# A change to a kernel

A Trainium2 kernel in raw Bass for eight cores. Each change is traced through the code before it is run; then its result is given, and at the end why.

## The inputs

From the reference program:

~~~python
kernel_name = 'mk_prb_d1_jaxref_1024_b3e958'
def setup_inputs(seed: int = 0):
    np.random.seed(seed)
    _w = jnp.asarray
    def _L0_attn_setup():
        import jax, jax.numpy as jnp
        import numpy as np
        EMBED_DIM = 1024
        NUM_HEADS = 16
        HEAD_DIM = EMBED_DIM // NUM_HEADS
        key = jax.random.key(seed)
        k1, k2, k3 = jax.random.split(key, 3)
        B, S, E = (2, 2048, EMBED_DIM)
        x = jax.random.normal(k1, (B, S, E), dtype=jnp.float32)
        w_qkv = jax.random.normal(k2, (3 * E, E), dtype=jnp.float32) * (1.0 / np.sqrt(E))
        w_out = jax.random.normal(k3, (E, E), dtype=jnp.float32) * (1.0 / np.sqrt(E))
        return {'x': x, 'w_qkv': w_qkv, 'w_out': w_out}
    _L0_attn_in = _L0_attn_setup()
    def _L0_ffn_setup():
        import jax, jax.numpy as jnp
        import numpy as np
        B, S, D, H, E, K = (4, 2048, 1024, 4096, 4, 2)
        key = jax.random.key(seed)
        ks = jax.random.split(key, 7)
        s1 = 1.0 / np.sqrt(D)
        s2 = 1.0 / np.sqrt(H)
        return {'x': jax.random.normal(ks[0], (B, S, D), jnp.float32), 'w1': jax.random.uniform(ks[1], (E, D, H), jnp.float32, -s1, s1), 'b1': jax.random.uniform(ks[2], (E, H), jnp.float32, -s1, s1), 'w2': jax.random.uniform(ks[3], (E, H, D), jnp.float32, -s2, s2), 'b2': jax.random.uniform(ks[4], (E, D), jnp.float32, -s2, s2), 'wr': jax.random.uniform(ks[5], (D, E), jnp.float32, -s1, s1), 'br': jax.random.uniform(ks[6], (E,), jnp.float32, -s1, s1)}
    _L0_ffn_in = _L0_ffn_setup()
    _d = {
        "L0_attn_x": _L0_attn_in["x"],
        "L0_attn_w_qkv": _L0_attn_in["w_qkv"],
        "L0_attn_w_out": _L0_attn_in["w_out"],
        "L0_ffn_w1": _L0_ffn_in["w1"],
        "L0_ffn_b1": _L0_ffn_in["b1"],
        "L0_ffn_w2": _L0_ffn_in["w2"],
        "L0_ffn_b2": _L0_ffn_in["b2"],
        "L0_ffn_wr": _L0_ffn_in["wr"],
        "L0_ffn_br": _L0_ffn_in["br"],
    }
    _x0 = _d["L0_attn_x"]
    _d["L0_attn_x"] = jax.random.normal(jax.random.fold_in(jax.random.key(seed), 1), (8, 2048, 1024), dtype=_x0.dtype)
    del _x0
    return _d
~~~

## The kernel

This version passes the check below. Parts that the changes do not touch are left out, as marked.

~~~python
import contextlib
import numpy as np
import concourse.bass as bass
import concourse.mybir as mybir
from concourse.bass_utils import run_bass_kernel_spmd
F32 = mybir.dt.float32
BF16 = mybir.dt.bfloat16
I32 = mybir.dt.int32
AF = mybir.ActivationFunctionType
ALU = mybir.AluOpType
AX = mybir.AxisListType
S = 2048
D = 1024
NE = 4
HID = 4096
NTS = 16
NDC = 8
NPAIR = 8
PITCH = 1152
FULL = 1024
CAP = 1088
ENGINES = ("sync", "gpsimd", "tensor", "vector", "scalar")
class _Plan:
    def __init__(self):
        self.blocks = [{e: [] for e in ENGINES}]
        self.conds = {}
    def brk(self, cond=None):
        self.blocks.append({e: [] for e in ENGINES})
        if cond is not None:
            self.conds[len(self.blocks) - 1] = cond
    def emit(self, eng, fn):
        self.blocks[-1][eng].append(fn)
    def choose(self, cond, arms):
        def two(e, eng, a, b):
            with e.If(cond(eng)):
                for f in a:
                    f(e)
            if b:
                with e.Else():
                    for f in b:
                        f(e)
        for eng in ENGINES:
            a, b = arms[0][eng], arms[1][eng]
            self.emit(eng, lambda e, eng=eng, a=a, b=b: two(e, eng, a, b))
    def run(self, nc):
        for k, blk_ops in enumerate(self.blocks):
            if not any(blk_ops[e] for e in ENGINES):
                continue
            cond = self.conds.get(k)
            def body(e, ops):
                if cond is None:
                    for f in ops:
                        f(e)
                else:
                    with e.If(cond(e)):
                        for f in ops:
                            f(e)
# ... lines 58 to 63 left out
def build_nc():
    nc = bass.Bass("TRN2", target_bir_lowering=False)
    x_h = nc.dram_tensor("x", [S, D], F32, kind="ExternalInput")
    wqk_h = nc.dram_tensor("wqk", [NPAIR, 128, 2048], F32, kind="ExternalInput")
    wv_h = nc.dram_tensor("wv", [2, 128, 4096], F32, kind="ExternalInput")
    wo_h = nc.dram_tensor("wo", [128, 8192], F32, kind="ExternalInput")
    w1_h = nc.dram_tensor("w1", [NE, D, HID], F32, kind="ExternalInput")
    b1_h = nc.dram_tensor("b1", [NE, HID], F32, kind="ExternalInput")
    w2_h = nc.dram_tensor("w2", [NE, HID, D], F32, kind="ExternalInput")
    b2_h = nc.dram_tensor("b2", [NE, D], F32, kind="ExternalInput")
    wr_h = nc.dram_tensor("wrt", [NE, D], F32, kind="ExternalInput")
    br_h = nc.dram_tensor("br", [NE], F32, kind="ExternalInput")
    y_h = nc.dram_tensor("y", [S, D], F32, kind="ExternalOutput")
    xn_h = nc.dram_tensor("xn_tm", [S, D], BF16, kind="Internal")
    base = (nc.sbuf_base + 31) // 32 * 32
    def at(name, shape, dt, off):
        return nc.alloc_sbuf_tensor_at(name, shape, dt, offset=base + off)
    top = [0]
    def small(name, shape, dt=F32):
        size = 2 if dt == BF16 else 4
        for s in shape[1:]:
            size *= s
        t = at(name, shape, dt, top[0])
        top[0] += (size + 31) // 32 * 32
        return t
    ident = small("ident", [128, 128])
    tri = small("tri", [128, 128])
    onesq = small("onesq", [128, 128])
    b1_sb = small("b1_sb", [128, 128])
    hfake = small("hfake", [128, 128], BF16)
    identb = small("identb", [128, 128], BF16)
    tri_bf = small("tri_bf", [128, 128], BF16)
    onz = small("onz", [128, 64], BF16)
    sel = small("sel", [128, 32])
    lowt = small("lowt", [128, 16])
    ceps = small("ceps", [128, 1])
    cneg8 = small("cneg8", [128, 1])
    c0125 = small("c0125", [128, 1])
    cneg1 = small("cneg1", [128, 1])
    cm05 = small("cm05", [128, 1])
    br_bc = small("br_bc", [128, 4])
    bst = small("bst", [128, 48])
    mv = small("mv", [128, 32])
    std_a = small("std_a", [128, 16])
    r_a = small("r_a", [128, 16])
    nmr_a = small("nmr_a", [128, 16])
    lraw = small("lraw", [128, 128])
    lgt = small("lgt", [128, 64])
    m1a = small("m1a", [128, 16])
    b1st = at("b1st", [32, 512], F32, top[0])
    cmpa = small("cmpa", [128, 256])
    cmpb = small("cmpb", [128, 256])
    cnt = small("cnt", [128, 64])
    mask2 = small("mask2", [128, 64])
    exa = small("exa", [128, 64])
    g2a = small("g2a", [128, 64])
    Sa = small("Sa", [128, 16])
    rSa = small("rSa", [128, 16])
    agate = small("agate", [128, 64])
    iot_i = at("iot_i", [128, 128], I32, top[0])
    coef = small("coef", [128, 128])
    tid_i = small("tid_i", [128, 16], I32)
    tid_f = small("tid_f", [128, 16])
    cumA = small("cumA", [128, 64])
    cumB = small("cumB", [128, 64])
    totf = small("totf", [128, 64])
    spf = small("spf", [128, 64])
    nef = small("nef", [128, 4])
    nmxf = small("nmxf", [128, 1])
    nmxi = small("nmxi", [128, 1], I32)
    nei = small("nei", [128, 4], I32)
    gateh = small("gateh", [128, 4])
    idx2 = small("idx2", [128, 2], I32)
    unf = small("unf", [128, 64])
    posf = small("posf", [128, 64])
    iotb = small("iotb", [128, 128], BF16)
    posi = small("posi", [128, 64], I32)
    hib = small("hib", [128, 64], BF16)
    lob = small("lob", [128, 64], BF16)
    g1b = small("g1b", [128, 64], BF16)
    g2b = small("g2b", [128, 64], BF16)
    g3b = small("g3b", [128, 64], BF16)
    idx_sb = small("idx_sb", [128, 64], I32)
    gate_sb = small("gate_sb", [128, 64])
    SMALL = 14080
    assert top[0] <= SMALL, top[0]
    o_xn, o_v, o_g, o_qk = SMALL, SMALL + 32768, SMALL + 65536, SMALL + 81920
    o_p = o_qk + 16384
    o_cat = o_p + 24576
    o_wv = o_cat + 32768
    o_wp = o_wv + 16384
    o_xg = o_wp + 8192
    xn_fm = at("xn_fm", [128, NDC * S], BF16, o_xn)
    v_sb = at("v_sb", [128, NTS * D], BF16, o_v)
    q_sb = [at(f"q{i}", [128, S], BF16, o_qk + 8192 * i) for i in range(2)]
    k_sb = [at(f"k{i}", [128, S], BF16, o_qk + 4096 + 8192 * i) for i in range(2)]
    p_sb = [at(f"p{i}", [128, 1024], BF16, o_g + 2048 * i) for i in range(4)]
    usb = [at(f"usb{i}", [128, 1024], F32, o_g + 8192 + 4096 * i) for i in range(2)]
    coefT = at("coefT", [128, S], BF16, o_p + 20480)
    cat = at("cat", [128, NPAIR * S], BF16, o_cat)
    wv = [at(f"wv{i}", [128, 4096], BF16, o_wv + 8192 * i) for i in range(2)]
    wo = at("wo_sb", [128, 8192], BF16, o_wv)
    wp = [at(f"wp{i}", [128, 2048], BF16, o_wp + 4096 * i) for i in range(2)]
    wr_bc = at("wr_bc", [128, 4096], F32, o_xg)
    junk = at("junk", [128, 1024], BF16, o_xg + 16384)
    ohB = at("ohB", [128, 64 * 80], BF16, o_xg)
    ohA = [at(f"ohA{i}", [128, 2048], BF16, o_xg + 10240 + 4096 * i) for i in range(2)]
    xt_off = [o_wv + 8192 + 4096 * t for t in range(2)] + [o_qk + 8192 + 4096 * t for t in range(2)] + \
        [o_p + 4096 * t for t in range(2, 6)] + [o_p + 4096 * t for t in range(2)] + \
        [o_cat + 4096 * t for t in range(2, 8)]
    xt = [at(f"xt{t}", [128, 2048], F32, xt_off[t]) if t % 2 == 0 else None for t in range(NTS)]
    xr = [at(f"xr{i}", [128, 1024], F32, o) for i, o in
          enumerate((o_wp, o_wp + 4096, o_p + 16384))]
    w1b = [at(f"w1b{i}", [128, 4096], BF16, o_xn + 8192 * i) for i in range(4)]
    h_sb = at("h_sb", [128, 16 * PITCH], BF16, o_v)
    gacc = at("gacc", [128, 1024], F32, o_v + 36864)
    c8 = at("c8", [8, 1024], F32, o_p + 16384)
    cst = at("cst", [128, 1024], BF16, o_wp + 6144)
    dst4 = [at(f"dst{i}", [128, 1024], F32, o_cat + 36864 + 4096 * i) for i in range(4)]
    gw = at("gw", [128, 4096], BF16, o_v + 40960)
    w2b = [at(f"w2b{i}", [128, 4096], BF16, o_qk + 8192 * i) for i in range(4)]
    yacc = at("yacc", [128, 9 * 1024], F32, o_cat)
    xg = at("xg", [128, 8 * PITCH], BF16, o_xg)
    xstA = [at(f"xstA{i}", [128, 1024], BF16, o_p + 8192 + 2048 * i) for i in range(4)]
    xstB = [at(f"xstB{i}", [128, 1024], BF16, o_cat + 36864 + 2048 * i) for i in range(9)]
    assert o_xg + 18432 <= nc.sbuf_top - base, (o_xg + 18432, nc.sbuf_top - base)
    def xtile(ts):
        return xt[ts - ts % 2][:, (ts % 2) * 1024:(ts % 2 + 1) * 1024]
    P01 = nc.alloc_psum_tensor("P01", [128, 1024], F32)
    P23 = nc.alloc_psum_tensor("P23", [128, 1024], F32)
    P45 = nc.alloc_psum_tensor("P45", [128, 1024], F32)
    P67 = nc.alloc_psum_tensor("P67", [128, 1024], F32)
    SB = [P01, P23]
    FB = [P67[:, 0:512], P67[:, 512:1024]]
    ctx = contextlib.ExitStack()
    names = ["SX", "SWR", "SWO", "SWRB", "SB2", "ST", "SV", "SS", "SG", "SXT", "SGW"]
    for pre, n in (("SXD", 8), ("SWV", 2), ("SWQ", 2), ("SXR", 3), ("SY", 3), ("SA", 2),
                   ("SGA", 9), ("SWA", 4), ("SWB", 4), ("SCD", 4), ("SAH", 4), ("SAL", 2), ("SXN", 4)):
        names += [f"{pre}{i}" for i in range(n)]
    sem = {n: ctx.enter_context(nc.semaphore(n)) for n in names}
    C = {n: 0 for n in sem}
    P = _Plan()
    def W(eng, s, v):
        if v > 0:
            P.emit(eng, lambda e, s=s, v=v: e.wait_ge(sem[s], v))
    def I(eng, s, fn, n=1):
        if n >= 16 and C[s] > 0:
            W(eng, s, C[s])
        C[s] += n
        v = C[s]
        P.emit(eng, lambda e, fn=fn, s=s, n=n: fn(e).then_inc(sem[s], n))
        return v
    def E(eng, fn):
        P.emit(eng, fn)
    def VD(fn):
        E("vector", fn)
        E("vector", lambda v: v.drain())
# ... lines 221 to 232 left out
    def load_wqk(hp):
        v_wq[hp] = I("gpsimd", f"SWQ{hp % 2}", lambda g: g.dma_start(wp[hp % 2][:], wqk_h.ap()[hp]), 16)
    def load_wv(i):
        I("gpsimd", f"SWV{i}", lambda g: g.dma_start(wv[i][:], wv_h.ap()[i]), 16)
# ... lines 237 to 250 left out
    def _consts2(g):
# ... lines 252 to 261 left out
        g.tensor_copy(iotb[:], iot_i[:])
        for e_ in range(NE):
            g.memset(sel[:, e_ * 8 + e_:e_ * 8 + e_ + 1], 1.0 / 32.0)
        g.affine_select(out=tri[:], in_=tri[:], compare_op=ALU.is_gt, fill=0.0,
# ... lines 266 to 278 left out
    def bias_columns():
        W("tensor", "SX", v_b1)
        v_t = 0
        for e_ in range(NE):
            v_t = I("tensor", "ST", lambda t, e_=e_: t.transpose(
                P45[0:128, e_ * 32:(e_ + 1) * 32], b1st[0:32, e_ * 128:(e_ + 1) * 128], ident[0:32, 0:32]))
        W("scalar", "ST", v_t)
        return I("scalar", "SS", lambda s: s.activation(b1_sb[:], P45[:, 0:128], AF.Identity))
# ... lines 287 to 295 left out
    mv3 = mv[:].rearrange("p (t c) -> p t c", c=2)
    def group(key, pre, mms, evict):
        def gen():
            b = bank_i[0] % 2
            bank_i[0] += 1
            W("tensor", *guard[b])
            for s, v in pre():
                W("tensor", s, v)
            for i, fn in enumerate(mms):
                f = lambda t, fn=fn: fn(t, FB[b])
                if i + 1 < len(mms):
                    E("tensor", f)
                else:
                    guard[b] = evict(FB[b], I("tensor", "ST", f))
                    done.add(key)
                yield
        return gen()
    def qk_group(hp, tt, isq, eng="vector"):
# ... lines 314 to 316 left out
        def pre():
            return [(f"SWQ{hp % 2}", v_wq[hp])] + [xn_ev[ts] for ts in range(tt * 4, tt * 4 + 4)]
        mms = [lambda t, bank, dc=dc: t.matmul(
            bank, w[:, dc * 256 + o:dc * 256 + o + 128],
            xn_fm[:, dc * S + tt * 512:dc * S + (tt + 1) * 512],
            start=(dc == 0), stop=(dc == NDC - 1)) for dc in range(NDC)]
        def evict(bank, v):
            W("vector", "ST", v)
            if hp == 1 and tt == 0:
                E("vector", lambda d: d.drain())
            e = I("vector", "SV", lambda d: d.tensor_copy(dst[:, tt * 512:(tt + 1) * 512], bank))
            (q_ev if isq else k_ev)[(hp, tt)] = ("SV", e)
            return ("SV", e)
        return group(("q" if isq else "k", hp, tt), pre, mms, evict)
    def v_group(half, ts, on_act):
        def pre():
            return [(f"SWV{half}", 16), xn_ev[ts]]
        mms = [lambda t, bank, dc=dc: t.matmul(
            bank, xn_fm[:, dc * S + ts * 128:dc * S + (ts + 1) * 128],
            wv[half][:, dc * 512:(dc + 1) * 512],
            start=(dc == 0), stop=(dc == NDC - 1)) for dc in range(NDC)]
        def evict(bank, v):
            dst, src = v_sb[:, ts * D + half * 512:ts * D + (half + 1) * 512], bank
            if on_act:
                W("scalar", "ST", v)
                r = ("SS", I("scalar", "SS", lambda s: s.activation(dst, src, AF.Identity)))
            else:
                W("vector", "ST", v)
                r = ("SV", I("vector", "SV", lambda d: d.tensor_copy(dst, src)))
            v_ev[(half, ts)] = r
            return r
        return group(("v", half, ts), pre, mms, evict)
    def run_all(g):
        for _ in g:
            pass
    def logit(ts, k, half):
        if (ts, k, half) == (3, 0, 0):
            W("vector", "SWRB", v_wr)
            W("vector", "SWR", C["SWR"])
            W("vector", "SG", v_c2)
        if half == 0:
            E("vector", lambda v: v.drain())
        E("vector", lambda v: v.scalar_tensor_tensor(
            junk[:, half * 512:(half + 1) * 512], xtile(ts)[:, half * 512:(half + 1) * 512], mv[:, 2 * ts:2 * ts + 1],
            wr_bc[:, k * 1024 + half * 512:k * 1024 + (half + 1) * 512],
            ALU.subtract, ALU.mult,
            accum_out=lraw[:, half * 64 + ts * 4 + k:half * 64 + ts * 4 + k + 1]))
# ... lines 364 to 391 left out
    def norm_rows(ts, v_nm):
        W("scalar", "SS", v_nm)
        if ts >= 4:
            W("scalar", "ST", v_tr[ts - 4])
            W("scalar", f"SXN{ts % 4}", C[f"SXN{ts % 4}"])
        v_xn[ts] = I("scalar", "SS", lambda s: s.activation(
            xnb[ts % 4][:], xtile(ts), AF.Identity, bias=nmr_a[:, ts:ts + 1], scale=r_a[:, ts:ts + 1]))
        W("gpsimd", "SS", v_xn[ts])
        I("gpsimd", f"SXN{ts % 4}", lambda e: e.dma_start(
            xn_h.ap()[ts * 128:(ts + 1) * 128, :], xnb[ts % 4][:]), 16)
    def transpose_in(ts):
        tb = SB[ts % 2]
        W("tensor", "SS", v_xn[ts])
        W("tensor", *trg[ts % 2])
        for dc in range(NDC):
            fn = (lambda t, dc=dc: t.matmul(
                tb[:, dc * 128:(dc + 1) * 128], xnb[ts % 4][:, dc * 128:(dc + 1) * 128],
                identb[:], start=True, stop=True))
            if dc < NDC - 1:
                E("tensor", fn)
            else:
                v_tr[ts] = I("tensor", "ST", fn)
    def transpose_out(ts):
        eng = "vector" if ts % 2 == 0 else "scalar"
        W(eng, "ST", v_tr[ts])
        dst = bass.AP(xn_fm, ts * 128, [[NDC * S, 128], [S, NDC], [1, 128]])
        src = SB[ts % 2][:].rearrange("p (c t) -> p c t", t=128)
        if ts % 2 == 0:
            xn_ev[ts] = ("SV", I("vector", "SV", lambda v: v.tensor_copy(dst, src)))
        else:
            xn_ev[ts] = ("SS", I("scalar", "SS", lambda s: s.activation(dst, src, AF.Identity)))
        trg[ts % 2] = xn_ev[ts]
    v_nm = norm_stats(0)
    for j in range(9):
# ... lines 426 to 435 left out
        if 2 <= j < 8:
            for ts in (2 * j - 4, 2 * j - 3):
                run_all(v_group(0, ts, True))
            if j % 2 == 1 and j < 7:
                run_all(qk_group(0, (j - 3) // 2, False))
                run_all(qk_group(0, (j - 3) // 2, True))
        if j < 8:
# ... lines 443 to 458 left out
    def geom(i):
        hp, qt, kb = steps[i]
        jd = max(kb - 4 * qt, 0)
        blocks = [(kb, 128 * jd, 512 - 128 * jd, 0)]
        if jd == 2:
            blocks.append((kb + 1, 384, 128, 256))
        return hp, qt, kb, blocks, blocks[-1][2] + blocks[-1][3]
    def need(key):
        while key not in done:
            fill(1)
    def emit_qk(i):
        hp, qt, kb, blocks, n = geom(i)
# ... lines 471 to 493 left out
        hp, qt, kb, blocks, n = geom(i)
# ... lines 495 to 507 left out
    def emit_av(i):
        hp, qt, kb, blocks, n = geom(i)
# ... lines 510 to 532 left out
        if kb % 2 or end:
            if kb == 1:
                W("tensor", *last_u[1])
            if end:
                two = [(p,) + blk for blk in blocks]
            else:
                two = [(p_sb[(i - 1) % 4],) + geom(i - 1)[3][0], (p,) + blocks[0]]
            sums = [(2 * (kk % 2) + h, 0, src, h, qo, m, o, kk == 0 or (kk == 1 and qt > 0), kk >= 4 * qt + 2)
                    for src, kk, qo, m, o in two for h in range(2)]
            if qt == 0 and kb == 1:
                sums[2:2] = [(2 + h, 32, two[0][0], h, 0, 512, 0, True, False) for h in range(2)]
            for k, (g, z, src, h, qo, m, o, st, sp) in enumerate(sums):
                fn = (lambda t, g=g, z=z, src=src, h=h, qo=qo, m=m, o=o, st=st, sp=sp: t.matmul(
                    P45[32 * g:32 * g + 32, 512 + qo:512 + qo + m], onz[:, z:z + 32],
                    src[:, h * 512 + o:h * 512 + o + m], start=st, stop=sp))
                if k + 1 == len(sums):
                    v_av[i] = I("tensor", "ST", fn)
                else:
                    E("tensor", fn)
        if end:
            n_u = hp * 4 + qt
            u = usb[n_u % 2]
            W("vector", "ST", v_val)
            if n_u >= 2:
                W("vector", *v_mult[divmod(n_u - 2, 4)])
            last_u[0] = ("SV", I("vector", "SV", lambda v: v.tensor_copy(u[:, 0:512], P45[:, 0:512])))
            W("vector", "ST", v_av[i])
            VD(lambda v: v.tensor_copy(u[0:64, 512:1024], P45[64:128, 512:1024]))
            last_u[1] = ("SV", I("vector", "SV", lambda v: v.tensor_tensor(
                u[0:64, 512:1024], P45[0:64, 512:1024], u[0:64, 512:1024], ALU.add)))
            copied = last_u[1]
            pend.append((i + 2, lambda: normalise(i + 3, hp, qt, u, copied)))
    def normalise(then, hp, qt, u, copied):
        W("scalar", *copied)
        v_ln = I("scalar", "SS", lambda s: s.activation(u[0:64, 512:1024], u[0:64, 512:1024], AF.Ln))
        W("scalar", "SS", v_ln)
        v_rx = 0
        for r in (64, 0):
            v_rx = I("scalar", "SS", lambda s, r=r: s.activation(
                u[r:r + 64, 512:1024], u[0:64, 512:1024], AF.Exp, scale=cneg1[0:64, 0:1]))
            if r:
                W("scalar", "SS", v_rx)
        eng, s = ("gpsimd", "SG") if hp < 3 else ("vector", "SV")
        def times():
            W(eng, "SS", v_rx)
            W(eng, *copied)
            v_mult[(hp, qt)] = (s, I(eng, s, lambda e: e.tensor_tensor(
                cat[:, hp * S + qt * 512:hp * S + (qt + 1) * 512], u[:, 0:512], u[:, 512:1024], ALU.mult)))
            u_read[0] = v_mult[(hp, qt)]
        later.append((then, times))
    fq = []
    popped = [0]
    def fill(n):
        while n > 0 and fq:
            try:
                next(fq[0])
                popped[0] += 1
                n -= 1
            except StopIteration:
                fq.pop(0)
        assert n <= 0 or not fq
    dveq = []
    for ts in (3, 2, 0, 1, 10, 11, 12, 13, 14, 15, 6, 7, 4, 5, 8, 9):
        for k in range(NE):
            for half in range(2):
                dveq.append(lambda ts=ts, k=k, half=half: logit(ts, k, half))
        if ts == 1:
            dveq.append(lambda: values_2())
    def values_2():
        E("vector", lambda v: v.drain())
        W("gpsimd", "SV", I("vector", "SV", lambda v: v.memset(cnt[:, 0:1], 0.0)))
        load_wv(1)
    lgt3 = lgt[:].rearrange("p (t k) -> p t k", k=4)
    rt = {}
    def r_logits():
        E("vector", lambda v: v.drain())
        VD(lambda v: v.tensor_tensor(lgt[:], lraw[:, 0:64], lraw[:, 64:128], ALU.add))
        VD(lambda v: v.tensor_tensor(lgt3, lgt3, bass.AP(r_a, 0, [[16, 128], [1, 16], [0, 4]]), ALU.mult))
        VD(lambda v: v.tensor_tensor(lgt3, lgt3, bass.AP(br_bc, 0, [[4, 128], [0, 16], [1, 4]]), ALU.add))
    def r_max():
        VD(lambda v: v.tensor_reduce(m1a[:], lgt3, AX.X, ALU.max))
        v_d = I("vector", "SV", lambda v: v.tensor_tensor(
            g2a[:].rearrange("p (t k) -> p t k", k=4), lgt3,
            bass.AP(m1a, 0, [[16, 128], [1, 16], [0, 4]]), ALU.subtract))
        W("scalar", "SV", v_d)
        rt["ex"] = I("scalar", "SS", lambda s: s.activation(exa[:], g2a[:], AF.Exp))
# ... lines 619 to 622 left out
    def r_cmp():
        E("vector", lambda v: v.tensor_tensor(cmpa4, l_j, l_e, ALU.is_gt))
        VD(lambda v: v.tensor_tensor(cmpb4, l_j, l_e, ALU.is_equal))
        VD(lambda v: v.tensor_tensor(cmpb4, cmpb4, bass.AP(lowt, 0, [[16, 128], [0, 16], [4, 4], [1, 4]]),
                                     ALU.mult))
        VD(lambda v: v.tensor_tensor(cmpa[:], cmpa[:], cmpb[:], ALU.add))
    def r_mask():
        VD(lambda v: v.tensor_reduce(cnt[:], cmpa[:].rearrange("p (q j) -> p q j", j=4), AX.X, ALU.add))
        VD(lambda v: v.tensor_single_scalar(mask2[:], cnt[:], 1.5, ALU.is_le))
    def r_gate():
        W("vector", "SS", rt["ex"])
        VD(lambda v: v.tensor_tensor(g2a[:], exa[:], mask2[:], ALU.mult))
        VD(lambda v: v.tensor_reduce(Sa[:], g2a[:].rearrange("p (t k) -> p t k", k=4), AX.X, ALU.add))
        VD(lambda v: v.reciprocal(rSa[:], Sa[:]))
    def r_gate2():
        VD(lambda v: v.tensor_tensor(
            agate[:].rearrange("p (t k) -> p t k", k=4), g2a[:].rearrange("p (t k) -> p t k", k=4),
            bass.AP(rSa, 0, [[16, 128], [1, 16], [0, 4]]), ALU.mult))
        coef3 = coef[:].rearrange("p (t k) -> p t k", k=8)
        E("vector", lambda v: v.memset(coef3[:, :, 4:8], 1.0))
        E("vector", lambda v: v.memset(coefT[:], 0.0))
        rt["coef"] = I("vector", "SV", lambda v: v.tensor_scalar(
            coef3[:, :, 0:4], agate[:].rearrange("p (t k) -> p t k", k=4), -1.0, 1.0, ALU.mult, ALU.add))
        fq.insert(1 if fq else 0, rank_group())
    def rank_group():
        def gen():
# ... lines 649 to 659 left out
            dveq[0:0] = [r_cum, r_slot, r_pos, r_hot, r_split] + [(lambda c=c: r_val(c)) for c in range(5)] + \
                [(lambda e_=e_, k=k: r_low(e_, k)) for e_ in range(NE) for k in range(4)]
            yield
        return gen()
    def r_cum():
        E("vector", lambda v: v.drain())
        E("vector", lambda v: v.tensor_copy(tid_f[:], tid_i[:]))
        VD(lambda v: v.tensor_copy(cumA[:], totf[:]))
        bufs = [cumA, cumB]
        for lev in range(4):
            d = 4 << lev
            src, dst = bufs[lev % 2], bufs[(lev + 1) % 2]
            E("vector", lambda v, src=src, dst=dst, d=d: v.tensor_copy(dst[:, 0:d], src[:, 0:d]))
            VD(lambda v, src=src, dst=dst, d=d: v.tensor_tensor(
                dst[:, d:64], src[:, d:64], src[:, 0:64 - d], ALU.add))
# ... lines 675 to 690 left out
    def r_pos():
        VD(lambda v: v.tensor_copy(posi[:], posf[:]))
        VD(lambda v: v.tensor_single_scalar(posi[:], posi[:], 7, ALU.arith_shift_right))
        VD(lambda v: v.tensor_copy(hib[:], posi[:]))
        VD(lambda v: v.scalar_tensor_tensor(lob[:], hib[:], -128.0, posf[:], ALU.mult, ALU.add))
        for tt in range(4):
            fq.insert(1 if fq else 0, coef_group(tt))
    def r_hot():
        W("vector", "SG", v_c2)
        VD(lambda v: v.tensor_tensor(
            hot[:].rearrange("p (q t) -> p q t", t=16), bass.AP(hib, 0, [[64, 128], [1, 64], [0, 16]]),
            bass.AP(iotb, 0, [[128, 128], [0, 64], [1, 16]]), ALU.is_equal))
    def r_split():
        VD(lambda v: v.tensor_copy(g1b[:], agate[:]))
        VD(lambda v: v.tensor_tensor(cumA[:], agate[:], g1b[:], ALU.subtract))
        VD(lambda v: v.tensor_copy(g2b[:], cumA[:]))
        VD(lambda v: v.tensor_tensor(cumB[:], cumA[:], g2b[:], ALU.subtract))
        VD(lambda v: v.tensor_copy(g3b[:], cumB[:]))
    def r_val(c):
        dst = bass.AP(ohB, c * 16, [[5120, 128], [80, 64], [1, 16]])
        src = hot[:].rearrange("p (q t) -> p q t", t=16)
        if c == 0:
            E("vector", lambda v: v.tensor_scalar(dst, src, tid_f[:, 0:1], None, ALU.mult))
        elif c == 1:
            E("vector", lambda v: v.tensor_tensor(
# ... lines 716 to 735 left out
    def oh_group(e_):
        def pre():
            return [("SV", rt[("low", e_)])]
        mms = [lambda t, bank, ts=ts: t.matmul(
            bank[:, 0:80], ohA[e_ % 2][:, ts * 128:(ts + 1) * 128],
            ohB[:, (ts * 4 + e_) * 80:(ts * 4 + e_ + 1) * 80],
            start=(ts == 0), stop=(ts == 15)) for ts in range(16)]
        def evict(bank, v):
            v_oh[e_] = v
            W("vector", "ST", v)
# ... lines 746 to 751 left out
            VD(lambda d: d.tensor_tensor(
                gate_sb[:, e_ * 16:(e_ + 1) * 16], cmpa[:, 96:112], cmpa[:, 64:80], ALU.add))
            if e_ == NE - 1:
                for half in range(2):
                    VD(lambda d, half=half: d.tensor_scalar(
# ... lines 757 to 761 left out
            return ("SV", rt["idx"])
        return group(("oh", e_), pre, mms, evict)
    def coef_group(tt):
        def gen():
# ... lines 766 to 787 left out
    def load_xr(ts):
        b = ts % 3
        if ts >= 3:
            W("sync", f"SY{b}", v_yst[ts - 3])
        v_xr[ts] = I("sync", f"SXR{b}", lambda e: e.dma_start(
            xr[b][:], x_h.ap()[ts * 128:(ts + 1) * 128, :]), 16)
    def store_y(ts, e):
        W("sync", "SV", e)
        v_yst[ts] = I("sync", f"SY{ts % 3}", lambda s: s.dma_start(
            y_h.ap()[ts * 128:(ts + 1) * 128, :], xr[ts % 3][:]), 16)
        if ts + 3 < NTS:
            load_xr(ts + 3)
    def o_group(ts, half):
        def pre():
            return [("SWO", 16), v_mult[(NPAIR - 1, ts // 4)]]
        mms = [lambda t, bank, ec=ec: t.matmul(
            bank, cat[:, ec * S + ts * 128:ec * S + (ts + 1) * 128],
            wo[:, ec * 1024 + half * 512:ec * 1024 + (half + 1) * 512],
            start=(ec == 0), stop=(ec == NDC - 1)) for ec in range(NDC)]
        def evict(bank, v):
            if half == 0:
                W("vector", f"SXR{ts % 3}", v_xr[ts])
            W("vector", "ST", v)
            e = I("vector", "SV", lambda d: d.tensor_tensor(
                xr[ts % 3][:, half * 512:(half + 1) * 512], bank,
                xr[ts % 3][:, half * 512:(half + 1) * 512], ALU.add))
            if half == 1:
                store_y(ts, e)
            return ("SV", e)
        return group(("o", ts, half), pre, mms, evict)
    w1v, w2v, xgv = {}, {}, {}
    def emit_w1(step, b):
        e_, u = divmod(step, 2)
        w1v[(step, b)] = I("gpsimd", f"SWA{b}", lambda g: g.dma_start(
            w1b[b][:].rearrange("p (dc hh) -> p dc hh", hh=512),
            w1_h.ap()[e_, :, u * 2048 + b * 512:u * 2048 + (b + 1) * 512]
            .rearrange("(dc p) hh -> p dc hh", p=128)), 16)
    def emit_w2(step, b):
        e_, u = divmod(step, 2)
        r0 = u * 2048 + b * 512
        w2v[(step, b)] = I("gpsimd", f"SWB{b}", lambda g: g.dma_start(
            w2b[b][:].rearrange("p (hc d2) -> p hc d2", d2=1024),
            w2_h.ap()[e_, r0:r0 + 512, :].rearrange("(hc p) d2 -> p hc d2", p=128)), 16)
    def gather(q, t, buf, free=0):
        W("gpsimd", "SXT", free)
        W("gpsimd", *u_read[0])
        return I("gpsimd", f"SGA{t}", lambda g: g.indirect_dma_start(
            buf[:], None, xn_h.ap(), bass.IndirectOffsetOnAxis(idx_sb[:, q:q + 1], 0)), 16)
    def transpose_rows(t, buf, v_ga):
        W("sync", f"SGA{t}", v_ga)
        C["SXT"] += 16
        E("sync", lambda s: s.dma_start_transpose(
            bass.AP(xg, t * 128, [[8 * PITCH, 128], [PITCH, 8], [1, 128]]), buf[:]).then_inc(sem["SXT"], 16))
    ne_reg = {}
    pair_fill = {hp: [] for hp in range(NPAIR)}
    for hp in range(NPAIR - 1):
        a = []
        for tt in range(4):
            a += [qk_group(hp + 1, tt, False), qk_group(hp + 1, tt, True)]
        if 1 <= hp <= 3:
            vs = [v_group(1, ts, False) for ts in ((), range(0, 5), range(5, 10), range(10, 16))[hp]]
            a = [x for q in range(4) for x in a[2 * q:2 * q + 2] + vs[q:q + 1]] + vs[4:]
        if hp == 0:
            late = []
            for ts in range(12, 16):
                late.append(v_group(0, ts, False))
            a = [qk_group(0, 2, False), qk_group(0, 2, True)] + late + \
                [qk_group(0, 3, False), qk_group(0, 3, True)] + a
        pair_fill[hp] = [(x, 8) for x in a]
    def cost(i):
        hp, qt, kb, blocks, n = geom(i)
        return 0.14 + 2 * n * 0.00095 + (2.0 if kb == 1 else 0.0)
# ... lines 860 to 865 left out
    for i in range(n_st):
        hp, qt, kb = steps[i]
# ... lines 868 to 906 left out
        if hp == 5 and qt == 3 and kb == 8:
            assert not dveq and ("oh", NE - 1) in done
            for eng in ENGINES:
                if eng != "vector":
                    W(eng, "SV", rt["idx"])
                E(eng, lambda e, eng=eng: ne_reg.__setitem__(
                    eng, [e.value_load(t) for t in [nei[0:1, k:k + 1] for k in range(NE)] + [nmxi[0:1, 0:1]]]))
            W("gpsimd", "SV", rt["idx"])
            for b in range(4):
# ... lines 916 to 943 left out
    DENSE = [(6, hc) for hc in (5, 9, 13)] + [(7, hc) for hc in (0, 2, 4, 6, 8, 11)]
    PH = [P45[:, 0:512], P45[:, 512:1024], P67[:, 0:512], P67[:, 512:1024]]
    PY = [P01, P23]
    WIDE = ([(t * 128, 128) for t in (0, 1, 2, 3)] + [(FULL, 64)] + [(t * 128, 128) for t in (4, 5, 6, 7)],
            [(0, 363), (363, 363), (726, 362)])
    EVEN = ([(t * 128, 128) for t in range(8)], [(0, 512), (512, 512)])
    def ffn(slot0, ntiles, first):
        state = {"h": 0, "y": 0, "a": 0, "c": 0, "gw": 0, "gwn": 0, "ts": 0}
        geluv, evict, auxev, hblk, ylast, gel = {}, {}, {}, {}, {}, {}
        def tile_q(e_, t):
            return e_ * 16 + slot0 // 128 + t
        def gathers(e_):
            return {t: gather(tile_q(e_, t), t, xstB[t], C["SXT"]) for t in range(ntiles)}
        def transposes(e_, v_ga):
            for t in range(ntiles):
                transpose_rows(t, xstB[t], v_ga[t])
            xgv[e_] = C["SXT"]
        def scatter(e_, t, v_st, part=0):
# ... lines 962 to 965 left out
            if part:
                r = slice(64 * part - 64, 64 * part)
                I("gpsimd", f"SAH{e_}", lambda g: g.indirect_dma_start(
                    y_h.ap(), bass.IndirectOffsetOnAxis(idx_sb[0:64, e_ * 16 + 8:e_ * 16 + 9], 0),
                    yacc[r, t * 1024:(t + 1) * 1024], None, compute_op=ALU.add), 16)
                return
            if t == 0 and e_ == 3:
# ... lines 973 to 975 left out
            I("gpsimd", "SA%d" % (t % 2), lambda g: g.indirect_dma_start(
                y_h.ap(), bass.IndirectOffsetOnAxis(idx_sb[:, q:q + 1], 0),
                yacc[:, t * 1024:(t + 1) * 1024], None, compute_op=ALU.add), 16)
        def emit_h(step, cols):
            e_, u = divmod(step, 2)
            if first and step == 0:
                E("scalar", lambda s: s.activation(hfake[:], b1_sb[:], AF.Gelu))
            if u == 0:
                W("tensor", "SXT", xgv[e_])
            for hc in range(16):
                b = hc // 4
                if hc % 4 == 0:
                    W("tensor", f"SWA{b}", w1v[(step, b)])
                v_g = 0
                for o, n in cols:
                    i = state["h"]
                    state["h"] += 1
                    bank = PH[i % 4]
                    if i - 4 in geluv:
                        W("tensor", "SS", geluv[i - 4])
                    for dc in range(NDC):
                        fn = (lambda t, b=b, hc=hc, dc=dc, o=o, n=n, bank=bank: t.matmul(
                            bank[:, 0:n],
                            w1b[b][:, dc * 512 + (hc % 4) * 128:dc * 512 + (hc % 4 + 1) * 128],
                            xg[:, dc * PITCH + o:dc * PITCH + o + n],
                            start=(dc == 0), stop=(dc == NDC - 1)))
                        if dc == NDC - 1:
                            v_g = I("tensor", "ST", fn)
                        else:
                            E("tensor", fn)
                    W("scalar", "ST", v_g)
                    col = e_ * 32 + u * 16 + hc
                    geluv[i] = I("scalar", "SS", lambda s, hc=hc, o=o, n=n, bank=bank, col=col: s.activation(
                        h_sb[:, hc * PITCH + o:hc * PITCH + o + n],
                        bank[:, 0:n], AF.Gelu, bias=b1_sb[:, col:col + 1]))
                    gel[(step, hc)] = geluv[i]
                if hc % 4 == 3:
                    hblk[(step, b)] = v_g
                if first and 1 <= step < 5 and hc in (2, 13):
                    W("tensor", "SGW", state["gwv"])
                    k = 2 * step - 2 + (hc == 13)
                    state["gw"] = g_rows([(j, 3 * 32 + k * 4 + j, gw, j * 1024, True, True)
                                          for j in range(4)], py_next, evict, hc == 13)
                    load_gw()
                if first and 1 <= step < 5 and hc == 14:
                    g_sum(NE - 1, C["SV"], py_next, evict)
                if first and (step, hc) in DENSE:
                    dense()
                if first and step == 0 and o_late:
                    o_tile(o_late.pop(0))
                if first and step == 0 and hc % 4 == 1:
                    W("gpsimd", "ST", v_g)
                    W("gpsimd", *u_read[0])
                    emit_w2(0, hc // 4)
                    if hc == 13:
                        load_gw()
        def py_next():
            i = state["y"]
            if i - 2 in evict:
                W("tensor", "SV", evict[i - 2])
            state["y"] += 1
            return i, PY[i % 2]
        def aux_next():
            i = state["a"]
            if i - 2 in auxev:
                W("tensor", "SV", auxev[i - 2])
            state["a"] += 1
            return i, (P45, P67)[i % 2]
        def g_rows(mms, nxt=None, ev=None, add=False):
            i, pt = (nxt or aux_next)()
            ev = auxev if ev is None else ev
            v_g = 0
            for half in range(2):
                for k, (grp, col, rhs, o, st, sp) in enumerate(mms):
                    fn = (lambda t, grp=grp, col=col, rhs=rhs, o=o, st=st, sp=sp, half=half: t.matmul(
                        pt[32 * grp:32 * grp + 32, half * 512:(half + 1) * 512],
                        bass.AP(hfake, col, [[128, 128], [0, 32]]),
                        rhs[:, o + half * 512:o + (half + 1) * 512], start=st, stop=sp))
                    if half == 1 and k == len(mms) - 1:
                        v_g = I("tensor", "ST", fn)
                    else:
                        E("tensor", fn)
            W("vector", "ST", v_g)
            if add:
                E("vector", lambda v: v.drain())
                ev[i] = I("vector", "SV", lambda v: v.tensor_tensor(gacc[:], pt[:], gacc[:], ALU.add))
            else:
                ev[i] = I("vector", "SV", lambda v: v.tensor_copy(gacc[:], pt[:]))
            return v_g
        def g_sum(e_, v_gacc, nxt=None, ev=None):
            i, pt = (nxt or aux_next)()
            ev = auxev if ev is None else ev
            W("tensor", "SV", v_gacc)
            v_g = 0
            for half in range(2):
                v_g = I("tensor", "ST", lambda t, half=half: t.matmul(
                    pt[0:8, half * 512:(half + 1) * 512], sel[:, e_ * 8:e_ * 8 + 8],
                    gacc[:, half * 512:(half + 1) * 512], start=True, stop=True))
            W("vector", "ST", v_g)
            if not state["c"]:
                W("vector", "SB2", 16)
            state["c"] = 1
            E("vector", lambda v: v.drain())
            ev[i] = I("vector", "SV", lambda v: v.tensor_tensor(c8[:], pt[0:8, :], c8[:], ALU.add))
        def o_tile(ts):
            i, pt = py_next()
            W("tensor", *v_mult[(NPAIR - 1, ts // 4)])
            v_o = 0
            for ec in range(NDC):
                for half in range(2):
                    fn = (lambda t, ec=ec, half=half: t.matmul(
                        pt[:, half * 512:(half + 1) * 512],
                        cat[:, ec * S + ts * 128:ec * S + (ts + 1) * 128],
                        wo[:, ec * 1024 + half * 512:ec * 1024 + (half + 1) * 512],
                        start=(ec == 0), stop=(ec == NDC - 1)))
                    if ec == NDC - 1 and half == 1:
                        v_o = I("tensor", "ST", fn)
                    else:
                        E("tensor", fn)
            W("vector", f"SXR{ts % 3}", v_xr[ts])
            W("vector", "ST", v_o)
            evict[i] = I("vector", "SV", lambda v: v.tensor_tensor(
                xr[ts % 3][:], pt[:], xr[ts % 3][:], ALU.add))
            store_y(ts, evict[i])
        def c_init():
            for b in range(3):
                W("vector", f"SY{b}", C[f"SY{b}"])
            E("vector", lambda v: v.memset(cst[:], 0.0))
            v_c8 = I("vector", "SV", lambda v: v.memset(c8[:], 0.0))
            W("sync", "SV", v_c8)
            I("sync", "SB2", lambda e: e.dma_start(c8[4:8, :], b2_h.ap()), 16)
            for b in range(3):
                W("gpsimd", f"SY{b}", C[f"SY{b}"])
        def load_gw():
            c = state["gwn"]
            if c == 8:
                return
            state["gwn"] += 1
            W("gpsimd", "ST", state["gw"])
            state["gwv"] = I("gpsimd", "SGW", lambda g: g.dma_start(
                gw[:].rearrange("p (hc d) -> p hc d", d=1024),
                w2_h.ap()[NE - 1, c * 512:(c + 1) * 512, :]
                .rearrange("(hc p) d -> p hc d", p=128)), 16)
        def c_final():
            E("vector", lambda v: v.drain())
            VD(lambda v: v.tensor_copy(cst[0:8, :], c8[:]))
            E("vector", lambda v: v.tensor_tensor(cst[32:40, :], c8[:], cst[0:8, :], ALU.subtract))
            state["cst"] = I("vector", "SV", lambda v: v.tensor_copy(cst[64:72, :], cst[0:8, :]))
            W("vector", "SXT", C["SXT"])
        def dense(aux=False):
            ts = state["ts"]
            state["ts"] += 1
            i, pt = aux_next() if aux else py_next()
            W("tensor", "SV", state["cst"])
            v_g = 0
            for half in range(2):
                v_g = I("tensor", "ST", lambda t, half=half: t.matmul(
                    pt[:, half * 512:(half + 1) * 512], coefT[0:96, ts * 128:(ts + 1) * 128],
                    cst[0:96, half * 512:(half + 1) * 512], start=True, stop=True))
            W("vector", "ST", v_g)
            W("vector", f"SCD{ts % 4}", C[f"SCD{ts % 4}"])
            ev = (auxev if aux else evict)
            ev[i] = I("vector", "SV", lambda v: v.tensor_copy(dst4[ts % 4][:], pt[:]))
            if ts == 0:
                W("gpsimd", "SA0", C["SA0"])
                W("gpsimd", "SA1", C["SA1"])
            W("gpsimd", "SV", ev[i])
            I("gpsimd", f"SCD{ts % 4}", lambda g: g.dma_start(
                y_h.ap()[ts * 128:(ts + 1) * 128, :], dst4[ts % 4][:], accum_op=ALU.add), 16)
        def last_tile(t):
            i, pt = py_next()
            q = tile_q(NE - 1, t)
            for half in range(2):
                c = slice(half * 512, (half + 1) * 512)
                v_y = 0
                for hc in range(16):
                    fn = (lambda tt, hc=hc, c=c: tt.matmul(
                        pt[:, c], h_sb[:, hc * PITCH + t * 128:hc * PITCH + t * 128 + 128],
                        w2b[hc // 4][:, (hc % 4) * 1024 + c.start:(hc % 4) * 1024 + c.stop],
                        start=(hc == 0), stop=(hc == 15)))
                    if hc == 15:
                        v_y = I("tensor", "ST", fn)
                    else:
                        E("tensor", fn)
                W("vector", "ST", v_y)
                yc = yacc[:, t * 1024 + half * 512:t * 1024 + (half + 1) * 512]
                evict[i] = I("vector", "SV", lambda v, c=c, yc=yc: v.scalar_tensor_tensor(
                    yc, pt[:, c], gate_sb[:, q:q + 1], yc, ALU.mult, ALU.add))
                W("gpsimd", "SV", evict[i])
                I("gpsimd", f"SAL{half}", lambda g, half=half, yc=yc: g.indirect_dma_start(
                    y_h.ap().rearrange("s (h c) -> (s h) c", h=2),
                    bass.IndirectOffsetOnAxis(idx2[:, half:half + 1], 0), yc, None, compute_op=ALU.add), 16)
        def emit_y(step, tiles):
            e_, u = divmod(step, 2)
            v_ga = 0
            last = len(tiles) - 1
            if first and step == 0:
                c_init()
            for p, (off, rows) in enumerate(tiles):
                t = off // 128
                if p == 1:
                    W("tensor", "SS", geluv[state["h"] - 1])
                if first and step < 6 and p == 1:
                    g_rows([(b, e_ * 32 + u * 16 + 4 * b + j, w2b[b], j * 1024, j == 0, j == 3)
                            for j in range(4) for b in range(4)])
                    v_ga = C["SV"]
                if first and step < 6 and p == 2:
                    g_sum(e_, v_ga)
                if first and step == 6 and 0 < p < 8:
                    dense(True)
                if first and step == 7 and p == last:
                    last_tile(t)
                    break
                i, pt = py_next()
                v_y = 0
                for hc in range(16):
                    b = hc // 4
                    if p == 0:
                        W("tensor", "SS", gel[(step, hc)])
                        if hc % 4 == 0:
                            W("tensor", f"SWB{b}", w2v[(step, b)])
                    if rows == 64 and hc % 2 == 0:
                        continue
                    for half in range(2):
                        for k in ((hc,) if rows == 128 else (hc - 1, hc)):
                            r = 0 if rows == 128 else 64 * (k % 2)
                            fn = (lambda tt, b=b, k=k, off=off, rows=rows, r=r, half=half, pt=pt: tt.matmul(
                                pt[r:r + rows, half * 512:(half + 1) * 512],
                                h_sb[:, k * PITCH + off:k * PITCH + off + rows],
                                w2b[b][:, (k % 4) * 1024 + half * 512:(k % 4) * 1024 + (half + 1) * 512],
                                start=(k * rows < 128), stop=((15 - k) * rows < 128)))
                            if hc == 15 and half == 1 and k == 15:
                                v_y = I("tensor", "ST", fn)
                            else:
                                E("tensor", fn)
                q = tile_q(e_, t)
                gate = gate_sb[:, q:q + 1] if rows == 128 else gateh[:, e_:e_ + 1]
                W("vector", "ST", v_y)
                if u == 0:
                    if p == 0:
                        W("vector", "SA0", C["SA0"])
                        W("vector", "SA1", C["SA1"])
                    evict[i] = I("vector", "SV", lambda v, t=t, gate=gate, pt=pt: v.tensor_scalar_mul(
                        yacc[:, t * 1024:(t + 1) * 1024], pt[:], gate))
                else:
                    evict[i] = I("vector", "SV", lambda v, t=t, gate=gate, pt=pt: v.scalar_tensor_tensor(
                        yacc[:, t * 1024:(t + 1) * 1024], pt[:], gate,
                        yacc[:, t * 1024:(t + 1) * 1024], ALU.mult, ALU.add))
                    scatter(e_, t, evict[i], int(rows == 64))
                    if len(tiles) == 9 and p == 6:
                        scatter(e_, 8, evict[i - 2], 2)
                ylast[step] = v_y
            if u == 1 and len(tiles) == 9:
                for eng in ("gpsimd", "vector"):
                    W(eng, f"SAH{e_}", C[f"SAH{e_}"])
            if auxev:
                W("tensor", "SV", max(auxev.values()))
            if first and step == 5:
                c_final()
        def expert(e_, tiles, cols):
            for step in (2 * e_, 2 * e_ + 1):
                v_ga = gathers(e_ + 1) if step % 2 == 1 and e_ < NE - 1 else None
                if step:
                    W("gpsimd", "ST", ylast[step - 1])
                    for b in range(4):
                        emit_w2(step, b)
                emit_h(step, cols)
                if v_ga:
                    W("sync", "ST", hblk[(step, 3)])
                    transposes(e_ + 1, v_ga)
                if step < 7:
                    for b in range(4):
# ... lines 1248 to 1250 left out
        def either(e_):
            kept = (C, state, geluv, evict, auxev, hblk, ylast, gel, w1v, w2v, xgv, v_xr, v_yst)
            before, late = [dict(d) for d in kept], list(o_late)
            arms, counts = [], []
            for shape in (WIDE, EVEN):
                for d, old in zip(kept, before):
                    d.clear()
                    d.update(old)
                o_late[:] = late
                main = P.blocks[-1]
                P.blocks[-1] = {e: [] for e in ENGINES}
# ... lines 1262 to 1277 left out
            geluv.update({k: C["SS"] for k in range(-4, 0)})
            evict.clear()
            evict.update({k: C["SV"] for k in range(-2, 0)})
            ylast[2 * e_ + 1] = C["ST"]
        if not first:
            for b in range(4):
                emit_w1(0, b)
            v_ga = gathers(0)
            transposes(0, v_ga)
            for b in range(4):
                emit_w2(0, b)
        for e_ in range(NE):
            if first:
                either(e_)
            else:
                expert(e_, *EVEN)
        if not first:
            W("gpsimd", "SA0", C["SA0"])
            W("gpsimd", "SA1", C["SA1"])
    def overflow():
        for eng in ENGINES:
            for s in C:
                if not s.startswith("SAH"):
                    W(eng, s, C[s])
        v_z = 0
        for e_ in range(NE):
            v_z = I("vector", "SV", lambda v, e_=e_: v.memset(gate_sb[0:64, e_ * 16 + 8:e_ * 16 + 9], 0.0))
        W("vector", "SV", v_z)
        ffn(FULL, (S - FULL) // 128, False)
    ffn(0, PITCH // 128, True)
    total = dict(C)
# ... lines 1309 to 1312 left out
    P.blocks[-1] = main
    P.choose(lambda eng: ne_reg[eng][NE] > CAP, (more, {e: [] for e in ENGINES}))
    for k in ("SA0", "SA1", "SAL0", "SAL1", "SCD0", "SCD1", "SCD2", "SCD3"):
        W("gpsimd", k, total[k])
    P.run(nc)
    return nc, ctx
_CACHE = {}
# ... lines 1320 to 1346 left out
~~~

## The check

Each version is built for the chip and then run in the instruction-level simulator with its race detector on. The run must end, and the outputs must be finite and agree with the reference within bounds. A version can fail by a data race, a semaphore race, a deadlock, NaN or inf, wrong values, a read of memory that it has not written, or a refusal by the build. The simulator fills memory that was never written with NaN and refuses most reads of bytes that still belong to an earlier tile.

## Change 1, to the kernel above

~~~diff
--- before.py
+++ after.py
@@ -176,7 +176,7 @@
           enumerate((o_wp, o_wp + 4096, o_p + 16384))]
     w1b = [at(f"w1b{i}", [128, 4096], BF16, o_xn + 8192 * i) for i in range(4)]
     h_sb = at("h_sb", [128, 16 * PITCH], BF16, o_v)
-    gacc = at("gacc", [128, 1024], F32, o_v + 36864)
+    gaccs = [at(f"gacc{i}", [128, 1024], F32, o) for i, o in enumerate((o_v + 36864, o_wp))]
     c8 = at("c8", [8, 1024], F32, o_p + 16384)
     cst = at("cst", [128, 1024], BF16, o_wp + 6144)
     dst4 = [at(f"dst{i}", [128, 1024], F32, o_cat + 36864 + 4096 * i) for i in range(4)]
@@ -567,7 +567,8 @@
         v_ln = I("scalar", "SS", lambda s: s.activation(u[0:64, 512:1024], u[0:64, 512:1024], AF.Ln))
         W("scalar", "SS", v_ln)
         v_rx = 0
-        for r in (64, 0):
+        late = hp >= 4
+        for r in (64, 0)[late:]:
             v_rx = I("scalar", "SS", lambda s, r=r: s.activation(
                 u[r:r + 64, 512:1024], u[0:64, 512:1024], AF.Exp, scale=cneg1[0:64, 0:1]))
             if r:
@@ -576,6 +577,8 @@
         def times():
             W(eng, "SS", v_rx)
             W(eng, *copied)
+            if late:
+                VD(lambda v: v.tensor_copy(u[64:128, 512:1024], u[0:64, 512:1024]))
             v_mult[(hp, qt)] = (s, I(eng, s, lambda e: e.tensor_tensor(
                 cat[:, hp * S + qt * 512:hp * S + (qt + 1) * 512], u[:, 0:512], u[:, 512:1024], ALU.mult)))
             u_read[0] = v_mult[(hp, qt)]
@@ -1015,10 +1018,10 @@
                     W("tensor", "SGW", state["gwv"])
                     k = 2 * step - 2 + (hc == 13)
                     state["gw"] = g_rows([(j, 3 * 32 + k * 4 + j, gw, j * 1024, True, True)
-                                          for j in range(4)], py_next, evict, hc == 13)
+                                          for j in range(4)], gaccs[1], py_next, evict, k > 0)
                     load_gw()
-                if first and 1 <= step < 5 and hc == 14:
-                    g_sum(NE - 1, C["SV"], py_next, evict)
+                if first and step == 4 and hc == 14:
+                    g_sum(NE - 1, gaccs[1], C["SV"], py_next, evict)
                 if first and (step, hc) in DENSE:
                     dense()
                 if first and step == 0 and o_late:
@@ -1041,7 +1044,7 @@
                 W("tensor", "SV", auxev[i - 2])
             state["a"] += 1
             return i, (P45, P67)[i % 2]
-        def g_rows(mms, nxt=None, ev=None, add=False):
+        def g_rows(mms, gacc, nxt=None, ev=None, add=False):
             i, pt = (nxt or aux_next)()
             ev = auxev if ev is None else ev
             v_g = 0
@@ -1062,7 +1065,7 @@
             else:
                 ev[i] = I("vector", "SV", lambda v: v.tensor_copy(gacc[:], pt[:]))
             return v_g
-        def g_sum(e_, v_gacc, nxt=None, ev=None):
+        def g_sum(e_, gacc, v_gacc, nxt=None, ev=None):
             i, pt = (nxt or aux_next)()
             ev = auxev if ev is None else ev
             W("tensor", "SV", v_gacc)
@@ -1177,10 +1180,10 @@
                     W("tensor", "SS", geluv[state["h"] - 1])
                 if first and step < 6 and p == 1:
                     g_rows([(b, e_ * 32 + u * 16 + 4 * b + j, w2b[b], j * 1024, j == 0, j == 3)
-                            for j in range(4) for b in range(4)])
+                            for j in range(4) for b in range(4)], gaccs[0], add=(u == 1))
                     v_ga = C["SV"]
-                if first and step < 6 and p == 2:
-                    g_sum(e_, v_ga)
+                if first and step < 6 and u == 1 and p == 2:
+                    g_sum(e_, gaccs[0], v_ga)
                 if first and step == 6 and 0 < p < 8:
                     dense(True)
                 if first and step == 7 and p == last:
~~~

### Trace

**1. Hunks, in order.**
- `gacc` becomes `gaccs`: [128,1024] F32, 4096 bytes each, at `o_v + 36864` and `o_wp`.
- `normalise`: for `hp >= 4` the Exp loop becomes `(64, 0)[late:]`, touching `u`, SS.
- `times`: when late, a vector copy of `u[0:64,512:1024]` to `u[64:128,512:1024]`, then a drain.
- `emit_h`: the gw row sums go to `gaccs[1]` with `add = k > 0`. Their `g_sum` runs only at step 4, hc 14 (PY banks).
- `g_rows` and `g_sum` take the accumulator as a parameter.
- `emit_y`: `gaccs[0]`, with add at u == 1. `g_sum` runs only at u == 1, p == 2 (P45/P67, c8).

**2. Late Exp.** `late` is True for hp 4 to 7, and `(64, 0)[True:]` is `(0,)`. One Exp runs in place on `u[0:64,512:1024]` after `W("scalar", "SS", v_ln)`. `v_rx` is its count. Is the upper half then filled before the multiply? In `times`, `W(eng, "SS", v_rx)` precedes the copy, and `VD` drains before `tensor_tensor`. For these hp `eng` is vector, so both sit on one queue. The copy has one SBUF input, fp32, starting at partition 0 and landing at 64, and the multiply's two inputs both start at partition 0. The Trainium skill (VectorE page) warns that same-engine program order alone does not make a read-after-write safe; the explicit drain is the kernel's fence here. Before `u` is reused, `W("vector", *v_mult[divmod(n_u - 2, 4)])` waits for the multiply. This closes.

**3. Arithmetic of the gw sum.** k = 2·step − 2 + (hc == 13). Step 1 gives k = 0 (copy) and k = 1 (add), step 2 gives 2 and 3, and step 4 gives 6 and 7. Eight chunks match the eight loads of `load_gw`. One sum at step 4, hc 14 adds row 3 into c8, before `c_final` at the end of step 5. The total is linear, so the algebra holds.

**4. Arithmetic of `gaccs[0]`.** Step 0 copies. Step 1 adds after `v.drain()` and is then summed with `W("tensor", "SV", v_gacc)`. Step 2 copies again. Can step 2 overwrite while step 1's `g_sum` reads? Its copy waits on ST of a later matmul, and the Trainium skill (TensorE page) says matmuls complete in program order. Closed. Bytes: h_sb ends at o_v + 36864 and gw begins at o_v + 40960, so gaccs[0] fits exactly between.

**5. PSUM parity.** In steps 0 to 5 `emit_y` now takes one aux tile at u = 0 and two at u = 1. `aux_next` waits on entry i − 2, and each step ends with `W("tensor", "SV", max(auxev.values()))`. PY uses drop by one in steps 1 to 3, and `py_next` guards by i − 2. `scatter(e_, 8, evict[i - 2], 2)` at p == 6 still names p == 4, since no PY tile is taken between. Part of `either` is left out; nothing printed breaks.

**6. First c8 use.** It moves from step 0 to step 1. `if not state["c"]: W("vector", "SB2", 16)` still precedes it. Closed.

**7. Who else owns `o_wp .. o_wp + 4096`?** With o_wp = o_wv + 16384 and o_wv = o_cat + 32768:
- wp[0]: projection weights, done before this point.
- xr[0]: `o_tile` and its stores. `c_init` puts `W("vector", f"SY{b}", ...)` on vector in step 0, before gaccs[1] is first written in step 1.
- cst begins at o_wp + 6144: disjoint.
- dst4[3]: o_cat + 36864 + 12288 = o_wv + 16384 = o_wp. It is first used at step 6, after the last gaccs[1] read, with an ST wait in `dense`. Disjoint in time.
- xstB[i]: o_cat + 36864 + 2048·i = o_wv + 4096 + 2048·i. For i = 6 this is o_wv + 16384 = o_wp, and for i = 7 it is o_wp + 2048. These two tiles are exactly the bytes of gaccs[1]. xstB[8] is o_wp + 4096 to o_wp + 6144, outside.

**8. When are xstB[6] and xstB[7] live?** `ffn(0, PITCH // 128, True)` gives ntiles = 9, so `gathers` covers t = 0 to 8. In `expert`, `v_ga = gathers(e_ + 1) if step % 2 == 1 and e_ < NE - 1` runs before `emit_h` at steps 1, 3 and 5. The buffers are read later: `W("sync", "ST", hblk[(step, 3)])` and then `transposes`. At step 1 they are live from the gather through the whole of `emit_h`, up to the transpose DMA.

**9. Step 1 by hand.**
- gpsimd: waits on SXT (earlier transposes) and u_read, then issues the gather with `buf[:]` = xstB[6], incrementing SGA6; likewise xstB[7] with SGA7.
- tensor at hc 2: waits on SGW for chunk 0, issued in step 0 at hc 13, before these gathers. It runs the row matmuls.
- vector: `W("vector", "ST", v_g)`, then `tensor_copy(gacc[:], pt[:])` writes all 4096 bytes at o_wp.

Does anything order that copy against the gathers? Vector waits only on ST. Tensor's waits in between are SWA, SS, SV and SGW. None is SGA6 or SGA7, and neither gather waits for this SV value. SGW for chunk 1 is issued later on gpsimd, so it would not cover hc 2. These are two writes to the same bytes with no order.

**10. The readers.** Sync waits for hc 15's ST and for SGA6, then transposes xstB[6]. Vector has meanwhile written gaccs[1] at hc 2 and added to it at hc 13, so the transposed rows can be fp32 sums read as bf16. The hc 13 add has no wait from sync either: sync's ST value says the matmuls are done, not that vector has evicted. At step 3 the next gather again writes over gaccs[1], which must carry chunks 0 to 3 from steps 1 and 2, and nothing saves them.

**11. Did the earlier placement have this conflict?** The single gacc at o_v + 36864 is outside xstB, and xr[0] and wp[0] at o_wp were dead by step 1. The new lifetime, steps 1 to 4, creates the overlap.

**12. Weighing.** The Exp change, the aux parity and the c8 order close. The placement of gaccs[1] does not. The first conflict is expected at step 1, between the gathers into xstB[6] and xstB[7] and the vector copy at hc 2, unordered on every schedule. Wrong token rows and a lost partial sum would follow, but the race detector should meet the unordered writes first. The forecast is a data race.

Verdict before the run: it fails with a data race (chance of passing: 3 in 100).

### Result

The version failed with a data race.

~~~text
RaceCondition: Single-core race (core 0)
WRITE(gacc1_143) without proper synchronization with prior op WRITE(xstB6_167) that updates SGA6 to 32, but this WRITE only waited on SGA6 >= 16. The prior op is SDMA packets on SWDGE queue 0 (qPoolDynamic) engines 0,1,2,3,4,5,6,7,8,9,10,11,12,13,14,15 (#55 on engine 0).
Prior Instruction I-882 :  PL DMACopy out=[dt.bfloat16@xstB6_167_set:[[1024, 128], [1, 1024]]] in=[dt.bfloat16@xn_tm_set:[[1024, 2048], [1, 1024]], dt.int32@idx_sb_100_set+22:[[64, 128], [1, 1]], R[Pool_last_index]] queue=qPoolDynamic mode=Copy oob_is_err=True cce_op=AluOpType.bypass single_packet=False ant_dge_precooked=False  update:S[SGA6]+=16
Current Instruction I-25402 : DVE TensorCopy out=[dt.float32@gacc1_143_set:[[1024, 128], [1, 1024]]] in=[dt.float32@P01_set:[[1024, 128], [1, 1024]]]  update:S[SV]++1
~~~

## Trying a fix

Steps 7 to 9 already found this fault. `gaccs[1]` at `o_wp` covers `xstB[6]` and `xstB[7]`. I-25402, a vector TensorCopy from P01 into `gacc1_143`, waited only for SGA6 >= 16, while gather I-882 into `xstB6_167` takes SGA6 to 32. The accumulator needs 4096 bytes that are free throughout steps 1 to 4.

~~~diff
--- before.py
+++ after.py
@@ -112,4 +112,5 @@
     m1a = small("m1a", [128, 16])
     b1st = at("b1st", [32, 512], F32, top[0])
+    o_gacc1 = top[0]
     cmpa = small("cmpa", [128, 256])
     cmpb = small("cmpb", [128, 256])
@@ -177,5 +178,5 @@
     w1b = [at(f"w1b{i}", [128, 4096], BF16, o_xn + 8192 * i) for i in range(4)]
     h_sb = at("h_sb", [128, 16 * PITCH], BF16, o_v)
-    gaccs = [at(f"gacc{i}", [128, 1024], F32, o) for i, o in enumerate((o_v + 36864, o_wp))]
+    gaccs = [at(f"gacc{i}", [128, 1024], F32, o) for i, o in enumerate((o_v + 36864, o_gacc1))]
     c8 = at("c8", [8, 1024], F32, o_p + 16384)
     cst = at("cst", [128, 1024], BF16, o_wp + 6144)
~~~

From `cmpa` to `tid_f` the small tensors total 2048 + 1024 + 128 + 256 + 512 + 128 = 4096 bytes, and `cumA` stays outside. They serve routing only, which the printed assertion puts largely before the experts, and `b1st` is consumed earlier. No total grows. The remaining risk is a late reader of `agate` or `coef` in left-out lines, or a second fault behind the race. A pass is likely. Chance of passing: 87 in 100.

The patched version passed the check.

The run confirms that moving `gaccs[1]` off the gather tiles ends the race; the patched version was not run on a chip. It cures the fault by address, adds no wait and gives up neither an overlap nor a part of the change. "They serve routing only" is false: `values_2` also sets `cnt[:, 0:1]` as a marker, and `iot_i` shares the bytes of `coef`. That left-out lines read none of these bytes late was a guess.

## Why change 1 failed

The deciding rule, from the Trainium skill's DMA page, is that data has landed only once the full semaphore increment has arrived. Nothing behind the vector copy's wait on ST supplies that for the new gather. Before the change the sums lay between `h_sb` and `gw`, where no gather writes. A chip would be harmed: even with lucky timing, step 3's gather falls inside a sum carried from step 1 to step 4.

The trace in hindsight. The forecast was right, and steps 7 to 9 decided it. Step 10's further faults, the transpose reading sums and the step 3 gather overwriting the carried total, share the address overlap; the message reports neither, and the patched version has neither, because `gaccs[1]` no longer touches `xstB`. The patched version keeps the late Exp copy, the reduced `g_sum` calls and the aux order, so the simulator raises nothing against steps 2 to 6. Step 5 rested partly on the left-out part of `either`. The last sentence of step 11 is false: the new address, not the longer lifetime, creates the overlap. The vector copy at hc 2 of step 1 would race with the gather even if no sum were carried past step 1; the longer lifetime adds the loss at step 3.

To carry over. When an accumulator is placed over reused bytes, or its lifetime there is stretched, compute the byte range of every alias and check each one's writes and reads, by engines and by DMA, against the whole new lifetime, including prefetch gathers issued before the step's compute.
